# A change to a kernel

A Trainium2 kernel in Tile for eight cores. Each change is traced through the code before it is run; then its result is given, and at the end why.

## The inputs

From the reference program:

~~~python
kernel_name = 'mk_prb_d2_jaxref_r8_cee307'
~~~

The reference program's inputs, by name, type and shape, before any split over the cores:

~~~text
L0_attn_x: bfloat16 [8, 512, 128]
L0_attn_W_DKV: bfloat16 [128, 32]
L0_attn_W_UK: bfloat16 [32, 128]
L0_attn_W_UV: bfloat16 [32, 128]
L0_attn_W_UQ: bfloat16 [128, 128]
L0_attn_W_O: bfloat16 [128, 128]
L0_ffn_w_gate: bfloat16 [352, 128]
L0_ffn_w_up: bfloat16 [352, 128]
L0_ffn_w_down: bfloat16 [128, 352]
L1_attn_qkv_w: bfloat16 [384, 128]
L1_attn_qkv_b: bfloat16 [384]
L1_attn_out_w: bfloat16 [128, 128]
L1_attn_out_b: bfloat16 [128]
L1_attn_decay_alpha: bfloat16 [16]
L1_ffn_Wg: bfloat16 [128, 32]
L1_ffn_W1: bfloat16 [32, 128, 128]
L1_ffn_b1: bfloat16 [32, 128]
L1_ffn_W2: bfloat16 [32, 128, 128]
L1_ffn_b2: bfloat16 [32, 128]
~~~

## The kernel

This version passes the check below.

~~~python
import numpy as np
import ml_dtypes
import concourse.bass as bass
from concourse import mybir
F = mybir.ActivationFunctionType
A = mybir.AluOpType
X = mybir.AxisListType.X
E = mybir.EngineType
BF = mybir.dt.bfloat16
F16 = mybir.dt.float16
F32 = mybir.dt.float32
U16 = mybir.dt.uint16
U32 = mybir.dt.uint32
I32 = mybir.dt.int32
BOUND0 = 64.0
BOUND1 = 30.0
def input_shard_spec():
    ax8 = ("core_a", "core_b", "hbm")
    return {"L0_attn_x": (ax8, None, None), "L0_ffn_w_gate": (ax8, None), "L0_ffn_w_up": (ax8, None), "L0_ffn_w_down": (ax8, None)}
def kernel(tc, ins, outs):
    nc = tc.nc
    V, S, G, T = nc.vector, nc.scalar, nc.gpsimd, nc.tensor
    ISQ = float(1.0 / np.sqrt(8.0))
    p = np.arange(128)
    bf = ml_dtypes.bfloat16
    c_id = nc.inline_tensor(np.eye(128).astype(np.float16), name="c_id")
    cb_np = np.zeros((128, 400), np.float32)
    cb_np[:, 0:128] = np.eye(128)
    cb_np[:, 128:256] = np.where(p[:, None] > p[None, :], -30000.0, 0.0)
    cb_np[:, 256:272] = p[:, None] // 8 == np.arange(16)[None, :]
    cb_np[:, 272:400] = 1.0
    c_cb = nc.inline_tensor(cb_np.astype(bf), name="c_cb")
    misc = np.zeros((128, 96), np.float32)
    for j in range(4):
        misc[:, j] = p // 8 % 4 == j
    misc[:, 4] = -p
    misc[:, 5] = -(128 - p)
    for d in (1, 2, 3):
        misc[:, 5 + d] = -(128 * d - p)
        misc[:, 8 + d] = -(p + 128 * (d - 1))
    misc[:, 12:16] = -0.5
    misc[:, 16:48] = np.arange(32)[None, :]
    misc[:, 48:64] = 1.0
    misc[:, 64:80] = p[:, None] // 8 == np.arange(16)[None, :]
    c_misc = nc.inline_tensor(misc, name="c_misc")
    c_dist = nc.inline_tensor(np.abs(p[:, None] - p[None, :]).astype(np.float32), name="c_dist")
    qi = p[:, None, None] + 128 * np.arange(4)[None, :, None]
    ki = np.arange(512)[None, None, :]
    c_mask4 = nc.inline_tensor(np.where(ki > qi, -1e30, 0.0).astype(np.float32), name="c_mask4")
    c_dist4 = nc.inline_tensor(np.abs(ki - qi).astype(np.float32), name="c_dist4")
    with (
        tc.sbuf_pool(name="cst", bufs=1) as cst,
        tc.sbuf_pool(name="wk", bufs=2) as wk,
        tc.sbuf_pool(name="wk1", bufs=1) as wk1,
        tc.sbuf_pool(name="pp", bufs=4) as pp,
        tc.sbuf_pool(name="pP", bufs=6) as pP,
        tc.psum_pool(name="psS", bufs=2) as psS,
        tc.psum_pool(name="psC", bufs=1) as psC,
        tc.psum_pool(name="psM", bufs=3) as psM,
        tc.tile_pool(name="dr", bufs=1, space=bass.MemoryType.DRAM) as dr,
    ):
        def ct(shape, dt, name):
            return cst.tile(shape, dt, name=name)
        def mm(shape, dt=F32):
            return psM.tile(shape, dt, name="mm", tag="mm")
        def load(dst, src, eng=None):
            (eng or nc.sync).dma_start(out=dst, in_=src)
        def sload(dst, src):
            nc.scalar.dma_start(out=dst, in_=src)
        nhalf = ct([128, 4], F32, "nhalf")
        x = ct([128, 4, 128], BF, "x")
        abc = ct([128, 16], BF, "abc")
        ident = ct([128, 128], F16, "ident")
        wgu = ct([88, 128], BF, "wgu")
        wdn = ct([16, 352], BF, "wdn")
        wdkv = ct([128, 32], BF, "wdkv")
        wuq = ct([128, 128], BF, "wuq")
        wukv = ct([32, 2, 128], BF, "wukv")
        ms = ct([128, 96], F32, "ms")
        cb = ct([128, 400], BF, "cb")
        dist = ct([128, 128], F32, "dist")
        wo = ct([128, 128], BF, "wo")
        qkvw = ct([128, 3, 128], BF, "qkvw")
        qkb = ct([128, 2], BF, "qkb")
        vb = ct([128, 128], BF, "vb")
        outw = ct([128, 128], BF, "outw")
        outb = ct([128, 128], BF, "outb")
        wg = ct([128, 32], BF, "wg")
        b2 = ct([32, 128], BF, "b2")
        b1p = ct([128, 128], BF, "b1p")
        w1 = ct([128, 32, 128], BF, "w1")
        w2 = ct([128, 32, 128], BF, "w2")
        dum = ct([1, 1], F32, "dum")
        load(x[:], ins["L0_attn_x"][0].rearrange("(n p) d -> p n d", p=128))
        sload(abc[:], ins["L1_attn_decay_alpha"][None, :].to_broadcast([128, 16]))
        load(cb[:], c_cb[:, :])
        sload(dist[:], c_dist[:, :])
        load(wdkv[:], ins["L0_attn_W_DKV"][:, :])
        load(wukv[:, 0], ins["L0_attn_W_UK"][:, :])
        load(wukv[:, 1], ins["L0_attn_W_UV"][:, :])
        load(ident[:], c_id[:, :])
        load(wgu[0:44], ins["L0_ffn_w_gate"][:, :])
        load(wgu[44:88], ins["L0_ffn_w_up"][:, :])
        load(wdn[:], ins["L0_ffn_w_down"][:, :])
        load(wuq[:], ins["L0_attn_W_UQ"][:, :])
        load(ms[:], c_misc[:, :])
        load(wo[:], ins["L0_attn_W_O"][:, :])
        load(qkvw[:], ins["L1_attn_qkv_w"].rearrange("(t o) i -> o t i", o=128))
        load(outb[:], ins["L1_attn_out_b"][None, :].to_broadcast([128, 128]))
        load(qkb[:], ins["L1_attn_qkv_b"][0:256].rearrange("(t o) -> o t", o=128))
        load(vb[:], ins["L1_attn_qkv_b"][256:384][None, :].to_broadcast([128, 128]))
        load(outw[:], ins["L1_attn_out_w"][:, :])
        load(wg[:], ins["L1_ffn_Wg"][:, :])
        load(b2[:], ins["L1_ffn_b2"][:, :])
        V.memset(b1p[:], 0.0)
        load(b1p[0:32], ins["L1_ffn_b1"][:, :])
        for i in range(4):
            load(w1[:, 8 * i:8 * i + 8], ins["L1_ffn_W1"][8 * i:8 * i + 8].rearrange("e d h -> d e h"))
        for i in range(4):
            load(w2[:, 8 * i:8 * i + 8], ins["L1_ffn_W2"][8 * i:8 * i + 8].rearrange("e h d -> h e d"))
        identb, neg, hsel, one_b = cb[:, 0:128], cb[:, 128:256], cb[:, 256:272], cb[0:16, 272:400]
        def layernorm_stats(src, n, name):
            st = wk.tile([128, n, 6], F32, name=name + "st")
            mv = wk.tile([128, n, 2], F32, name=name + "mv")
            for i in range(n):
                V.bn_stats(out=st[:, i], in_=src(i))
            for i in range(n):
                V.bn_aggr(out=mv[:, i], in_=st[:, i])
            rs = wk.tile([128, n], F32, name=name + "rs")
            G.tensor_scalar(out=rs[:], in0=mv[:, :, 1], scalar1=1e-5, scalar2=1.0, op0=A.add, op1=A.mult)
            G.tensor_tensor(out=rs[:], in0=rs[:], in1=nhalf[:, 0:n], op=A.pow)
            return mv, rs
        def guard(qf_, kT_, bound, tag, nm):
            mx2 = wk.tile([16, 2], F32, name="gm" + tag)
            sqs = []
            for t, src in ((0, qf_), (1, kT_)):
                sq = wk.tile([128, 512], BF, name="sq")
                V.tensor_tensor(out=sq[:], in0=src[:], in1=src[:], op=A.mult)
                ph_ = mm([16, 512])
                T.matmul(ph_[:], hsel, sq[:], start=True, stop=True)
                sqs.append(ph_)
            for t in range(2):
                V.tensor_reduce(out=mx2[:, t:t + 1], in_=sqs[t][:], axis=X, op=A.max)
            fl = wk.tile([16, 1], BF, name="gf" + tag)
            V.tensor_scalar(out=fl[:], in0=mx2[:, 0:1], scalar1=mx2[:, 1:2], scalar2=bound * abs(bound), op0=A.mult, op1=A.is_gt)
            pf = mm([128, 1])
            T.matmul(pf[:], one_b, fl[:], start=True, stop=True)
            ok = ct([128, 1], F32, "ok" + tag)
            V.tensor_scalar(out=ok[:], in0=pf[:], scalar1=0.5, scalar2=None, op0=A.is_lt)
            mcols = ms[:, 0:4] if nm == 4 else ms[:, 64:80]
            mko = ct([128, nm], F32, "mko" + tag)
            V.tensor_scalar(out=mko[:], in0=mcols, scalar1=ok[:, 0:1], scalar2=None, op0=A.mult)
            bad = ct([1, 1], I32, "bad" + tag)
            V.tensor_scalar(out=bad[:], in0=ok[0:1], scalar1=0.5, scalar2=None, op0=A.is_lt)
            return ok, bad, mko
        def ctx_T(cxr, src, ok=None):
            ctn = wk.tile([128, 16, 8], F16, name="ctn")
            if ok is None:
                V.tensor_tensor(out=ctn[:], in0=src, in1=cxr.unsqueeze(2).to_broadcast([128, 16, 8]), op=A.mult)
            else:
                V.scalar_tensor_tensor(out=ctn[:], in0=src, scalar=ok, in1=cxr.unsqueeze(2).to_broadcast([128, 16, 8]),
                                       op0=A.mult, op1=A.mult)
            pt = mm([128, 128], F16)
            T.transpose(pt[:], ctn[:].rearrange("p h d -> p (h d)"), ident[:])
            cT_ = wk.tile([128, 128], F16, name="ctxT")
            V.tensor_copy(cT_[:], pt[:])
            return cT_
        def safe_attention(bad, q_, k_, v_of, bias4, coef, wo_, res):
            rv = nc.values_load(bad[:], min_val=0, max_val=1, skip_runtime_bounds_check_because="0/1 flag")
            with tc.If(rv > 0):
                with tc.For_i(0, 4, 1) as qb:
                    qs = bass.ds(qb * 128, 128)
                    bt = wk1.tile([128, 512], F32, name="sbias")
                    load(bt[:], bias4[:, bass.ds(qb, 1)].rearrange("p o k -> p (o k)"))
                    cx = psC.tile([128, 16, 9], F32, name="cx", tag="cx")
                    for h in range(16):
                        r = slice(32 * (h // 4), 32 * (h // 4) + 32)
                        q1 = wk1.tile([128, 128], F16, name="sq1")
                        V.tensor_scalar(out=q1[r], in0=q_[r, qs], scalar1=ms[r, h % 4:h % 4 + 1], scalar2=None, op0=A.mult)
                        ps = psS.tile([128, 512], F32, name="s", tag="s")
                        T.matmul(ps[:], q1[r], k_[r], start=True, stop=True)
                        sc = wk1.tile([128, 512], F32, name="ssc")
                        V.scalar_tensor_tensor(out=sc[:], in0=bt[:], scalar=coef(h), in1=ps[:], op0=A.mult, op1=A.add)
                        m_ = wk1.tile([128, 1], F32, name="sm")
                        V.tensor_reduce(out=m_[:], in_=sc[:], axis=X, op=A.max)
                        V.tensor_scalar(out=m_[:], in0=m_[:], scalar1=-1.0, scalar2=None, op0=A.mult)
                        P = wk1.tile([128, 512], F16, name="sP")
                        S.activation(P[:], sc[:], F.Exp, bias=m_[:, 0:1])
                        pt = mm([128, 4, 128], F16)
                        for kb in range(4):
                            T.transpose(pt[:, kb], P[:, 128 * kb:128 * kb + 128], ident[:])
                        PT = wk1.tile([128, 4, 128], F16, name="sPT")
                        V.tensor_copy(PT[:], pt[:])
                        for kb in range(4):
                            T.matmul(cx[:, h], PT[:, kb], v_of(kb, h), start=h == 0 and kb == 0, stop=h == 15 and kb == 3, skip_group_check=True)
                    rc = wk1.tile([128, 16], F32, name="rc")
                    V.reciprocal(out=rc[:], in_=cx[:, :, 8])
                    cT_ = ctx_T(rc[:], cx[:, :, 0:8])
                    acc = mm([128, 128])
                    T.matmul(acc[:], cT_[:], wo_, start=True, stop=True)
                    rv_ = res[:, bass.ds(qb, 1)].rearrange("p o d -> p (o d)")
                    V.tensor_tensor(out=rv_, in0=acc[:], in1=rv_, op=A.add)
        def qstats(nat, P, n, nb, tag, pre=1.0, tie=False, wp=None):
            wp = wp or wk1
            am = wp.tile([P, n, nb], F32, name="am" + tag)
            V.tensor_reduce(out=am[:], in_=nat, axis=X, op=A.max, apply_absolute_value=True)
            sc = wp.tile([P, n, nb], F32, name="sc" + tag)
            V.tensor_scalar(out=sc[:], in0=am[:], scalar1=pre / 6.0, scalar2=1e-12, op0=A.mult, op1=A.max)
            r = wp.tile([P, n, nb], F32, name="r" + tag)
            V.tensor_scalar(out=r[:], in0=sc[:], scalar1=(1.0 + 2.0 ** -22 if tie else 1.0) / pre, scalar2=None, op0=A.mult)
            sh = wp.tile([P, n, nb], F16, name="sh" + tag)
            V.tensor_copy(sh[:], sc[:])
            V.reciprocal(out=r[:], in_=r[:])
            return r, sh
        def qscale(src, st, P, n, nb, tag, f32=True, tt=None, wp=None):
            wp = wp or wk1
            xs = wp.tile([P, n, 16, nb], F32 if f32 else F16, name="xs" + tag)
            (tt or V).tensor_tensor(out=xs[:], in0=src, in1=st[0][:].unsqueeze(2).to_broadcast([P, n, 16, nb]), op=A.mult)
            return xs
        def qround(xs, st, P, n, nb, out, tag, f32=True, tt=None, wp=None):
            wp = wp or wk1
            tt = tt or V
            D_, I_, M_, C_ = (F32, I32, 0x7F800000, 1.5 * 2.0 ** 22) if f32 else (F16, U16, 0x7C00, 768.0)
            e = wp.tile([P, n, 16, nb], D_, name="e" + tag)
            V.tensor_scalar(out=e[:].bitcast(I_), in0=xs[:].bitcast(I_), scalar1=M_, scalar2=None, op0=A.bitwise_and)
            V.tensor_scalar(out=e[:], in0=e[:], scalar1=1.0, scalar2=C_, op0=A.max, op1=A.mult)
            tt.tensor_tensor(out=xs[:], in0=xs[:], in1=e[:], op=A.add)
            tt.tensor_tensor(out=xs[:], in0=xs[:], in1=e[:], op=A.subtract)
            tt.tensor_tensor(out=out, in0=xs[:], in1=st[1][:].unsqueeze(2).to_broadcast([P, n, 16, nb]), op=A.mult)
        CH = ((0, 128), (128, 128), (256, 96))
        x1 = ct([128, 4, 128], F32, "x1")
        x1b = ct([128, 4, 128], F32, "x1b")
        xr = ct([128, 4, 128], F32, "xr")
        va = ct([128, 4, 16, 9], F16, "va")
        va1 = ct([128, 4, 16, 9], F32, "va1")
        qm = ct([128, 16, 512], F16, "qm")
        kT = ct([128, 512], F16, "kT")
        qf = ct([128, 512], F16, "qf")
        minew = ct([128, 136], F16, "minew")
        everyw = ct([128, 8, 136], F16, "everyw")
        xqT = ct([128, 512], F16, "xqT")
        dtab = ct([128, 16, 128], BF, "dtab")
        tab = ct([128, 8, 16], F32, "tab")
        al = ct([128, 16], F32, "al")
        nal = ct([128, 16], F32, "nal")
        targ = ct([128, 8, 16], F32, "targ")
        ax = ct([128, 16], F32, "ax")
        def attn0(qb, cx=None, part=slice(None)):
            first = cx is None
            if first:
                cx = psC.tile([128, 16, 9], F32, name="cx", tag="cx")
            units = [(kb, gp) for kb in range(qb, -1, -1) for gp in range(2)]
            for kb, gp in units[part]:
                ps = psS.tile([128, 2, 4, 128], F32, name="s", tag="s")
                for gi in range(2):
                    g = 2 * gp + gi
                    r = slice(32 * g, 32 * g + 32)
                    T.matmul(ps[:, gi], kT[r, 128 * kb:128 * kb + 128], qm[r, 0:4, 128 * qb:128 * qb + 128], start=True, stop=True)
                P = pP.tile([128, 2, 4, 128], BF, name="P", tag="P")
                S.activation(P[:], ps[:], F.Exp)
                if kb == qb:
                    G.affine_select(out=P[:], in_=P[:], pattern=[[0, 2], [0, 4], [1, 128]], compare_op=A.is_ge, fill=0.0, base=0, channel_multiplier=-1)
                for gi in range(2):
                    for j in range(4):
                        h = 4 * (2 * gp + gi) + j
                        T.matmul(cx[:, h], P[:, gi, j], va[:, kb, h], start=first, stop=(kb, gp, gi, j) == (0, 1, 1, 3), skip_group_check=True)
                        first = False
            return cx
        hh2 = {}
        def ffn_gate(i):
            if i % 2 == 0:
                hh2[0] = wk.tile([128, 2, 16, 22], F32, name="hh")
            pg = mm([128, 22, 16])
            T.matmul(pg[:].rearrange("p b j -> p (b j)"), xqT[:, 128 * i:128 * i + 128], everyw[:, :, 0:44], start=True, stop=True)
            pu = mm([128, 22, 16])
            T.matmul(pu[:].rearrange("p b j -> p (b j)"), xqT[:, 128 * i:128 * i + 128], everyw[:, :, 44:88], start=True, stop=True)
            th = wk.tile([128, 22, 16], F32, name="th")
            S.activation(th[:], pg[:], F.Tanh, scale=0.5)
            return hh2[0], th, pg, pu
        def ffn_h(i, g_):
            hh, th, pg, pu = g_
            h1 = wk.tile([128, 22, 16], F32, name="h1")
            V.scalar_tensor_tensor(out=h1[:], in0=th[:], scalar=1.0, in1=pg[:], op0=A.add, op1=A.mult)
            V.tensor_tensor(out=hh[:, i % 2].rearrange("p j b -> p b j"), in0=h1[:], in1=pu[:], op=A.mult)
        def ffn_quant(hh):
            hq = wk.tile([128, 2, 16, 22], F16, name="hq")
            st = qstats(hh[:].rearrange("p n j b -> p n b j"), 128, 2, 22, "h", pre=0.5, wp=wk)
            xs = qscale(hh[:], st, 128, 2, 22, "h", f32=False, wp=wk)
            qround(xs, st, 128, 2, 22, hq[:], "h", f32=False, wp=wk)
            return hq
        def ffn_hT(hq):
            res = []
            for k_ in range(2):
                hf = hq[:, k_].rearrange("p j b -> p (j b)")
                pt = mm([128, 3, 128], F16)
                for c, (o, w) in enumerate(CH):
                    T.transpose(pt[0:w, c], hf[:, o:o + w], ident[:])
                hT = pp.tile([128, 3, 128], F16, name="hT", tag="hT")
                V.tensor_copy(hT[:, 0:2], pt[:, 0:2])
                V.tensor_copy(hT[0:96, 2], pt[0:96, 2])
                res.append(hT)
            return res
        def out0(i, cx, _):
            rc = wk.tile([128, 16], F32, name="rc")
            V.reciprocal(out=rc[:], in_=cx[:, :, 8])
            cT_ = ctx_T(rc[:], cx[:, :, 0:8], ok0[:, 0:1])
            return cT_
        def x1_of(i, cT_, hT):
            acc = mm([128, 128])
            for c, (o, w) in enumerate(CH):
                T.matmul(acc[:], hT[0:w, c], everyw[0:w, :, 88 + 16 * c:104 + 16 * c], start=c == 0, stop=False)
            T.matmul(acc[:], cT_[:], wo[:], start=False, stop=True)
            V.tensor_tensor(out=x1[:, i], in0=acc[:], in1=xr[:, i], op=A.add)
            G.tensor_tensor(out=x1b[:, i], in0=x1[:, i], in1=outb[:], op=A.add)
        xn2T = ct([128, 512], F16, "xn2T")
        def ln2_stats(i0):
            return layernorm_stats(lambda i: x1[:, i0 + i], 2, "l1")
        def ln2_apply(i0, mr):
            for k_ in range(2):
                i = i0 + k_
                xn2 = wk.tile([128, 128], F16, name="xn2")
                V.tensor_scalar(out=xn2[:], in0=x1[:, i], scalar1=mr[0][:, k_, 0:1], scalar2=mr[1][:, k_:k_ + 1], op0=A.subtract, op1=A.mult)
                pt = mm([128, 128], F16)
                T.transpose(pt[:], xn2[:], ident[:])
                V.tensor_copy(xn2T[:, 128 * i:128 * i + 128], pt[:])
        hg = ct([128, 4, 32, 128], BF, "hg")
        def moe1(i):
            for e8 in range(4):
                ph = psS.tile([128, 2, 4, 128], F32, name="s", tag="s")
                for gi in range(2):
                    e0 = 8 * e8 + 4 * gi
                    for k_ in range(4):
                        T.matmul(ph[:, gi, k_], w1[:, e0 + k_], xn2T[:, 128 * i:128 * i + 128], start=k_ == 0, stop=False, skip_group_check=True)
                    T.matmul(ph[:, gi], b1p[:], identb[:, e0:e0 + 4].unsqueeze(2).to_broadcast([128, 4, 128]), start=False, stop=True, skip_group_check=True)
                S.activation(hg[:, i, 8 * e8:8 * e8 + 8].rearrange("p (a b) t -> p a b t", a=2), ph[:], F.Gelu)
        wqkvT = ct([128, 3, 128], BF, "wqkvT")
        outwT = ct([128, 128], BF, "outwT")
        with tc.manual_schedule(engines={E.Activation, E.DVE, E.Pool}):
            G.memset(nhalf[:], -0.5)
            G.memset(va[:], 1.0)
            G.memset(va1[:], 1.0)
            V.memset(dum[:], 0.0)
            V.memset(minew[:, 88:136], 0.0)
            S.activation(dum[:], dum[:], F.Exp)
            S.activation(ax[:], abc[:], F.Abs)
            S.activation(ax[:], ax[:], F.Exp, scale=-1.0)
            S.activation(ax[:], ax[:], F.Ln, bias=1.0)
            mv, rs = layernorm_stats(lambda i: x[:, i], 4, "l0")
            pw = mm([32, 128], BF)
            T.transpose(pw[:], wdkv[:], identb)
            wdT_ = wk1.tile([32, 128], BF, name="wdT_")
            V.tensor_copy(wdT_[:], pw[:])
            pw2 = mm([128, 256])
            T.matmul(pw2[:], wdT_[:], wukv[:].rearrange("p a b -> p (a b)"), start=True, stop=True)
            wkv = wk1.tile([128, 256], F16, name="wkv")
            V.tensor_copy(wkv[:], pw2[:])
            V.scalar_tensor_tensor(out=al[:], in0=abc[:], scalar=0.0, in1=ax[:], op0=A.max, op1=A.add)
            V.tensor_scalar(out=nal[:], in0=al[:], scalar1=-1.0, scalar2=None, op0=A.mult)
            xn = wk1.tile([128, 4, 128], F16, name="xn")
            xnT = wk1.tile([128, 512], F16, name="xnT")
            pt = mm([128, 512], F16)
            for i in range(4):
                V.tensor_scalar(out=xn[:, i], in0=x[:, i], scalar1=mv[:, i, 0:1], scalar2=rs[:, i:i + 1], op0=A.subtract, op1=A.mult)
                T.transpose(pt[:, 128 * i:128 * i + 128], xn[:, i], ident[:])
            for h in range(8):
                S.activation(dtab[:, h], dist[:], F.Exp, scale=nal[:, h:h + 1])
            wgn = wgu[:].rearrange("p (n b j) -> p n b j", n=1, j=16)
            stg = qstats(wgn, 88, 1, 8, "wg", tie=True)
            V.tensor_copy(xnT[:], pt[:])
            xsg = qscale(wgn.rearrange("p n b j -> p n j b"), stg, 88, 1, 8, "wg", tt=G)
            pk = mm([128, 512])
            T.matmul(pk[:], wkv[:, 0:128], xnT[:], start=True, stop=True)
            S.copy(kT[:], pk[:])
            pq = mm([128, 512])
            T.matmul(pq[:], wuq[:], xnT[:], start=True, stop=True)
            wdnn = wdn[:].rearrange("p (n b j) -> p n b j", n=1, j=16)
            std = qstats(wdnn, 16, 1, 22, "wd", tie=True)
            xsd = qscale(wdnn.rearrange("p n b j -> p n j b"), std, 16, 1, 22, "wd", tt=G)
            V.tensor_scalar(out=qf[:], in0=pq[:], scalar1=ISQ, scalar2=None, op0=A.mult)
            pv = mm([128, 4, 128])
            for i in range(4):
                T.matmul(pv[:, i], xnT[:, 128 * i:128 * i + 128], wkv[:, 128:256], start=True, stop=True)
            S.copy(va[:, :, :, 0:8], pv[:].rearrange("p n (h d) -> p n h d", d=8))
            ok0, bad0, mko0 = guard(qf, kT, BOUND0, "0", 4)
            for h in range(8, 16):
                S.activation(dtab[:, h], dist[:], F.Exp, scale=nal[:, h:h + 1])
            for j in range(4):
                V.tensor_scalar(out=qm[:, j], in0=qf[:], scalar1=mko0[:, j:j + 1], scalar2=None, op0=A.mult)
            G.tensor_copy(xr[:], x[:])
            safe_attention(bad0, qf, kT, lambda kb, h: va[:, kb, h], c_mask4, lambda h: ms[:, 48:49], wo[:], xr)
            cx0 = attn0(0)
            wgq = wk1.tile([88, 1, 16, 8], F16, name="wgq")
            qround(xsg, stg, 88, 1, 8, wgq[:], "wg", tt=G)
            wdq = wk1.tile([16, 1, 16, 22], F16, name="wdq")
            qround(xsd, std, 16, 1, 22, wdq[:], "wd", tt=G)
            xnf = wk1.tile([128, 4, 16, 8], F32, name="xnf")
            for i in range(4):
                V.tensor_scalar(out=xnf[:, i].rearrange("p j b -> p b j"), in0=x[:, i].rearrange("p (b j) -> p b j", j=16),
                                scalar1=mv[:, i, 0:1], scalar2=rs[:, i:i + 1], op0=A.subtract, op1=A.mult)
            xq = wk1.tile([128, 4, 16, 8], F16, name="xq")
            stx = qstats(xnf[:].rearrange("p n j b -> p n b j"), 128, 4, 8, "x")
            xsx = qscale(xnf[:], stx, 128, 4, 8, "x")
            cx1 = attn0(1)
            pw = mm([128, 88], F16)
            T.transpose(pw[:], wgq[:, 0].rearrange("p j b -> p (j b)"), ident[0:88, 0:88])
            pw1 = mm([128, 48], F16)
            for c, (o, w) in enumerate(CH):
                T.transpose(pw1[0:w, 16 * c:16 * c + 16], wdq[:, 0].rearrange("p j b -> p (j b)")[:, o:o + w], ident[0:16, 0:16])
            V.tensor_copy(minew[:, 0:88], pw[:])
            V.tensor_copy(minew[:, 88:120], pw1[:, 0:32])
            V.tensor_copy(minew[0:96, 120:136], pw1[0:96, 32:48])
            with tc.collective(replica_groups=[list(range(8))], shared_outs=[everyw[:]], sems=1) as cc:
                (recv,) = cc.sems
                cc.remote_dma_broadcast_einops(everyw[:], minew[:], remote_sem=recv, repeat="R p f -> S p R f")
                cc.wait_inc(recv, 16, acquire=[everyw[:]])
            qround(xsx, stx, 128, 4, 8, xq[:], "x")
            c0 = out0(0, cx0, None)
            pt2 = mm([128, 512], F16)
            for i in range(4):
                T.transpose(pt2[:, 128 * i:128 * i + 128], xq[:, i].rearrange("p j b -> p (j b)"), ident[:])
            V.tensor_copy(xqT[:], pt2[:])
            g0 = ffn_gate(0)
            ffn_h(0, g0)
            g1 = ffn_gate(1)
            ffn_h(1, g1)
            c1 = out0(1, cx1, None)
            cx2 = attn0(2)
            hq = ffn_quant(g0[0])
            hTa, hTb = ffn_hT(hq)
            x1_of(0, c0, hTa)
            x1_of(1, c1, hTb)
            mr = ln2_stats(0)
            c2 = out0(2, cx2, None)
            ln2_apply(0, mr)
            cx3 = attn0(3, None, slice(0, 4))
            g2 = ffn_gate(2)
            ffn_h(2, g2)
            g3 = ffn_gate(3)
            ffn_h(3, g3)
            cx3 = attn0(3, cx3, slice(4, 8))
            V.tensor_tensor(out=targ[:], in0=ms[:, 4:12].unsqueeze(2).to_broadcast([128, 8, 16]),
                            in1=al[:].unsqueeze(1).to_broadcast([128, 8, 16]), op=A.mult)
            S.activation(tab[:], targ[:], F.Exp)
            hq = ffn_quant(g2[0])
            c3 = out0(3, cx3, None)
            hTc, hTd = ffn_hT(hq)
            x1_of(2, c2, hTc)
            x1_of(3, c3, hTd)
            mr = ln2_stats(2)
            pw = mm([128, 3, 128], BF)
            for t in range(3):
                T.transpose(pw[:, t], qkvw[:, t], identb)
            V.tensor_copy(wqkvT[:], pw[:])
            pw = mm([128, 128], BF)
            T.transpose(pw[:], outw[:], identb)
            V.tensor_copy(outwT[:], pw[:])
            ln2_apply(2, mr)
            moe1(0)
            moe1(1)
            pq = mm([128, 512])
            T.matmul(pq[:], wqkvT[:, 0], xn2T[:], start=True, stop=True)
            qf1 = ct([128, 512], F16, "qf1")
            qkbf = ct([128, 2], F32, "qkbf")
            V.tensor_copy(qkbf[:], qkb[:])
            V.tensor_scalar(out=qf1[:], in0=pq[:], scalar1=qkbf[:, 0:1], scalar2=ISQ, op0=A.add, op1=A.mult)
            pk = mm([128, 512])
            T.matmul(pk[:], wqkvT[:, 1], xn2T[:], start=True, stop=True)
            kT1 = ct([128, 512], F16, "kT1")
            V.tensor_scalar(out=kT1[:], in0=pk[:], scalar1=qkbf[:, 1:2], scalar2=None, op0=A.add)
            pl = mm([128, 4, 32])
            for i in range(4):
                T.matmul(pl[:, i], xn2T[:, 128 * i:128 * i + 128], wg[:], start=True, stop=True)
            lg = ct([128, 4, 32], F32, "lg")
            V.tensor_copy(lg[:], pl[:])
            mx = ct([128, 4, 8], F32, "mx")
            ix = ct([128, 4, 8], U32, "ix")
            for i in range(4):
                V.max(out=mx[:, i], in_=lg[:, i])
                V.max_index(out=ix[:, i], in_max=mx[:, i], in_values=lg[:, i])
            ixf = ct([128, 4, 2], F32, "ixf")
            V.tensor_copy(ixf[:], ix[:, :, 0:2])
            ld = ct([128, 4, 33], F32, "ld")
            V.tensor_tensor(out=ld[:, :, 0:32], in0=lg[:], in1=mx[:, :, 0:1].to_broadcast([128, 4, 32]), op=A.subtract)
            V.tensor_tensor(out=ld[:, :, 32:33], in0=mx[:, :, 1:2], in1=mx[:, :, 0:1], op=A.subtract)
            S.activation(ld[:], ld[:], F.Tanh, scale=0.5)
            den = ct([128, 4, 33], F32, "den")
            V.tensor_scalar(out=den[:], in0=ld[:], scalar1=-1.0, scalar2=1.0, op0=A.mult, op1=A.add)
            V.reciprocal(out=den[:], in_=den[:])
            V.scalar_tensor_tensor(out=ld[:], in0=ld[:], scalar=1.0, in1=den[:], op0=A.add, op1=A.mult)
            zz = ct([128, 4], F32, "zz")
            V.tensor_reduce(out=zz[:], in_=ld[:, :, 0:32], axis=X, op=A.add)
            V.reciprocal(out=zz[:], in_=zz[:])
            pd = ct([128, 4], F32, "pd")
            V.tensor_scalar(out=pd[:], in0=ld[:, :, 32], scalar1=-0.5, scalar2=0.5, op0=A.mult, op1=A.add)
            V.tensor_tensor(out=pd[:], in0=pd[:], in1=zz[:], op=A.mult)
            moe1(2)
            S.activation(pd[:], pd[:], F.Tanh)
            wt = ct([128, 2, 4], F32, "wt")
            V.tensor_scalar(out=wt[:, 0], in0=pd[:], scalar1=0.5, scalar2=0.5, op0=A.mult, op1=A.add)
            V.tensor_scalar(out=wt[:, 1], in0=pd[:], scalar1=-0.5, scalar2=0.5, op0=A.mult, op1=A.add)
            cw = ct([128, 4, 32], F32, "cw")
            cw2 = ct([128, 4, 32], F32, "cw2")
            cwh = ct([128, 4, 32], F16, "cwh")
            io = ms[:, 16:48].unsqueeze(1).to_broadcast([128, 4, 32])
            for k_, dst in ((0, cw), (1, cw2)):
                V.tensor_tensor(out=dst[:], in0=io, in1=ixf[:, :, k_:k_ + 1].to_broadcast([128, 4, 32]), op=A.is_equal)
                V.tensor_tensor(out=dst[:], in0=dst[:], in1=wt[:, k_].unsqueeze(2).to_broadcast([128, 4, 32]), op=A.mult)
            V.tensor_tensor(out=cwh[:], in0=cw[:], in1=cw2[:], op=A.add)
            pcw = mm([32, 512], F16)
            for i in range(4):
                T.transpose(pcw[:, 128 * i:128 * i + 128], cwh[:, i], ident[:])
            cwT = ct([32, 512], BF, "cwT")
            V.tensor_copy(cwT[:], pcw[:])
            dcw = dr.tile([4, 32, 128], BF, name="dcw")
            load(dcw[:, :, :].rearrange("i e t -> e i t"), cwT[:].rearrange("e (i t) -> e i t", i=4))
            crep = []
            for i in range(4):
                cr = wk.tile([128, 32, 128], BF, name="crep")
                for hf_ in range(2):
                    load(cr[:, 16 * hf_:16 * hf_ + 16], dcw[i, 16 * hf_:16 * hf_ + 16, :].unsqueeze(0).to_broadcast([128, 16, 128]))
                crep.append(cr)
            ok1, bad1, mko1 = guard(qf1, kT1, BOUND1, "1", 16)
            for h in range(16):
                (G if h in (6, 7, 14, 15) else V).tensor_scalar(out=qm[:, h], in0=qf1[:], scalar1=mko1[:, h:h + 1], scalar2=1.0, op0=A.mult, op1=A.mult)
            pv = mm([128, 4, 128])
            for i in range(4):
                T.matmul(pv[:, i], xn2T[:, 128 * i:128 * i + 128], wqkvT[:, 2], start=True, stop=True)
            V.tensor_tensor(out=va1[:, :, :, 0:8], in0=pv[:].rearrange("p n (h d) -> p n h d", d=8),
                            in1=vb[:].rearrange("p (h d) -> p h d", d=8).unsqueeze(1).to_broadcast([128, 4, 16, 8]), op=A.add)
            vd = ct([128, 4, 4, 16, 9], BF, "vd")
            for qb in range(4):
                for kb in range(4):
                    if qb == kb:
                        G.tensor_copy(vd[:, kb, qb], va1[:, kb])
                    else:
                        ti = 2 + (qb - kb) - 1 if qb > kb else 5 + (kb - qb) - 1
                        G.tensor_tensor(out=vd[:, kb, qb], in0=va1[:, kb], in1=tab[:, ti].unsqueeze(2).to_broadcast([128, 16, 9]), op=A.mult)
            moe1(3)
            safe_attention(bad1, qf1, kT1, lambda kb, h: vd[:, kb, kb, h], c_dist4, lambda h: nal[:, h:h + 1], outwT[:], x1b)
            accm = mm([128, 4, 128])
            for i in range(4):
                T.matmul(accm[:, i], cwT[:, 128 * i:128 * i + 128], b2[:], start=i == 0, stop=False, skip_group_check=True)
            def hs(i):
                for e8 in range(4):
                    V.tensor_tensor(out=hg[:, i, 8 * e8:8 * e8 + 8], in0=hg[:, i, 8 * e8:8 * e8 + 8], in1=crep[i][:, 8 * e8:8 * e8 + 8], op=A.mult)
            def w2mm(i):
                for e in range(32):
                    T.matmul(accm[:, i], hg[:, i, e], w2[:, e], start=False, stop=e == 31 and i == 3, skip_group_check=True)
            def attn1(qb):
                cx = psC.tile([128, 3, 16, 9], F32, name="cx", tag="cx")
                order = [qb] + [kb for kb in range(4) if kb != qb]
                first = True
                for n_, kb in enumerate(order):
                    for gp in range(2):
                        ps = psS.tile([128, 2, 4, 128], F32, name="s", tag="s")
                        for gi in range(2):
                            g = 2 * gp + gi
                            T.matmul(ps[:, gi], kT1[:, 128 * kb:128 * kb + 128], qm[:, 4 * g:4 * g + 4, 128 * qb:128 * qb + 128], start=True, stop=True)
                        P = pP.tile([128, 2, 4, 128], BF, name="P", tag="P")
                        S.activation(P[:], ps[:], F.Exp)
                        if kb == qb:
                            V.tensor_tensor(out=P[:], in0=P[:], in1=dtab[:, 8 * gp:8 * gp + 8].rearrange("p (a b) q -> p a b q", a=2), op=A.mult)
                        side = 0 if kb < qb else (1 if kb > qb else 2)
                        for gi in range(2):
                            for j in range(4):
                                h = 4 * (2 * gp + gi) + j
                                T.matmul(cx[:, side, h], P[:, gi, j], vd[:, kb, qb, h], start=first,
                                         stop=(n_, gp, gi, j) == (3, 1, 1, 3), skip_group_check=True)
                                first = False
                return cx
            fin = ct([128, 4, 128], BF, "fin")
            def out1(qb, cx):
                tot = wk.tile([128, 16, 9], F32, name="tot")
                t2 = wk.tile([128, 16, 9], F32, name="t2")
                if qb > 0:
                    V.tensor_tensor(out=t2[:], in0=cx[:, 0], in1=tab[:, 0].unsqueeze(2).to_broadcast([128, 16, 9]), op=A.mult)
                    V.tensor_tensor(out=tot[:], in0=cx[:, 2], in1=t2[:], op=A.add)
                if qb < 3:
                    t3 = wk.tile([128, 16, 9], F32, name="t3")
                    V.tensor_tensor(out=t3[:], in0=cx[:, 1], in1=tab[:, 1].unsqueeze(2).to_broadcast([128, 16, 9]), op=A.mult)
                    V.tensor_tensor(out=tot[:], in0=(tot[:] if qb > 0 else cx[:, 2]), in1=t3[:], op=A.add)
                rc = wk.tile([128, 16], F32, name="rc")
                V.reciprocal(out=rc[:], in_=tot[:, :, 8])
                cT_ = ctx_T(rc[:], tot[:, :, 0:8], ok1[:, 0:1])
                acc = mm([128, 128])
                T.matmul(acc[:], cT_[:], outwT[:], start=True, stop=True)
                w2mm(qb)
                V.tensor_tensor(out=x1b[:, qb], in0=accm[:, qb], in1=x1b[:, qb], op=A.add)
                V.tensor_tensor(out=fin[:, qb], in0=acc[:], in1=x1b[:, qb], op=A.add)
            every = ct([128, 4, 8, 128], BF, "every")
            def send(i):
                with tc.collective(replica_groups=[list(range(8))], shared_outs=[every[:, i]], sems=1) as cc:
                    (recv,) = cc.sems
                    cc.remote_dma_broadcast_einops(every[:, i], fin[:, i], remote_sem=recv, repeat="R p f -> S p R f")
                    cc.wait_inc(recv, 16, acquire=[every[:, i]])
                for hf_ in range(2):
                    (nc.scalar if i == 3 and hf_ else nc.sync).dma_start(out=outs[0][4 * hf_:4 * hf_ + 4, 128 * i:128 * i + 128, :].rearrange("r p d -> p r d"), in_=every[:, i, 4 * hf_:4 * hf_ + 4])
            for qb in range(4):
                hs(qb)
                cx = attn1(qb)
                out1(qb, cx)
                send(qb)
~~~

## The check

Each version is built for the chip and then run in the instruction-level simulator with its race detector on. The run must end, and the outputs must be finite and agree with the reference within bounds. A version can fail by a data race, a semaphore race, a deadlock, NaN or inf, wrong values, a read of memory that it has not written, or a refusal by the build. The simulator fills memory that was never written with NaN and refuses most reads of bytes that still belong to an earlier tile. Tile gives a tile its slot at its first write; tiles of one tag take their slots in the order in which the code first writes them, while other ready work may be reordered; a deadlock over slots is found when the kernel is built.

## Change 1, to the kernel above

~~~diff
--- before.py
+++ after.py
@@ -87,10 +87,11 @@
         outb = ct([128, 128], BF, "outb")
         wg = ct([128, 32], BF, "wg")
         b2 = ct([32, 128], BF, "b2")
-        b1p = ct([128, 128], BF, "b1p")
         w1 = ct([128, 32, 128], BF, "w1")
         w2 = ct([128, 32, 128], BF, "w2")
         dum = ct([1, 1], F32, "dum")
+        hg = ct([128, 4, 32, 128], BF, "hg")
+        w1h = w1[:].bitcast(F16)
         load(x[:], ins["L0_attn_x"][0].rearrange("(n p) d -> p n d", p=128))
         sload(abc[:], ins["L1_attn_decay_alpha"][None, :].to_broadcast([128, 16]))
         load(cb[:], c_cb[:, :])
@@ -112,10 +113,12 @@
         load(outw[:], ins["L1_attn_out_w"][:, :])
         load(wg[:], ins["L1_ffn_Wg"][:, :])
         load(b2[:], ins["L1_ffn_b2"][:, :])
-        V.memset(b1p[:], 0.0)
-        load(b1p[0:32], ins["L1_ffn_b1"][:, :])
         for i in range(4):
-            load(w1[:, 8 * i:8 * i + 8], ins["L1_ffn_W1"][8 * i:8 * i + 8].rearrange("e d h -> d e h"))
+            load(w1[0:127, 8 * i:8 * i + 8], ins["L1_ffn_W1"][8 * i:8 * i + 8, 0:127].rearrange("e d h -> d e h"))
+        load(w1[127:128], ins["L1_ffn_b1"][:, :].rearrange("(o e) h -> o e h", o=1))
+        V.memset(hg[:, 0], 0.0)
+        for i in range(2):
+            load(hg[0:127, 0, 16 * i:16 * i + 16], ins["L1_ffn_W1"][16 * i:16 * i + 16, 127:128].rearrange("e o h -> o e h").to_broadcast([127, 16, 128]))
         for i in range(4):
             load(w2[:, 8 * i:8 * i + 8], ins["L1_ffn_W2"][8 * i:8 * i + 8].rearrange("e h d -> h e d"))
         identb, neg, hsel, one_b = cb[:, 0:128], cb[:, 128:256], cb[:, 256:272], cb[0:16, 272:400]
@@ -130,7 +133,7 @@
             G.tensor_scalar(out=rs[:], in0=mv[:, :, 1], scalar1=1e-5, scalar2=1.0, op0=A.add, op1=A.mult)
             G.tensor_tensor(out=rs[:], in0=rs[:], in1=nhalf[:, 0:n], op=A.pow)
             return mv, rs
-        def guard(qf_, kT_, bound, tag, nm):
+        def guard(qf_, kT_, bound, tag, nm, fill=lambda: None):
             mx2 = wk.tile([16, 2], F32, name="gm" + tag)
             sqs = []
             for t, src in ((0, qf_), (1, kT_)):
@@ -139,6 +142,7 @@
                 ph_ = mm([16, 512])
                 T.matmul(ph_[:], hsel, sq[:], start=True, stop=True)
                 sqs.append(ph_)
+            fill()
             for t in range(2):
                 V.tensor_reduce(out=mx2[:, t:t + 1], in_=sqs[t][:], axis=X, op=A.max)
             fl = wk.tile([16, 1], BF, name="gf" + tag)
@@ -217,13 +221,15 @@
             xs = wp.tile([P, n, 16, nb], F32 if f32 else F16, name="xs" + tag)
             (tt or V).tensor_tensor(out=xs[:], in0=src, in1=st[0][:].unsqueeze(2).to_broadcast([P, n, 16, nb]), op=A.mult)
             return xs
-        def qround(xs, st, P, n, nb, out, tag, f32=True, tt=None, wp=None):
+        def qexp(xs, P, n, nb, tag, f32=True, wp=None):
             wp = wp or wk1
-            tt = tt or V
             D_, I_, M_, C_ = (F32, I32, 0x7F800000, 1.5 * 2.0 ** 22) if f32 else (F16, U16, 0x7C00, 768.0)
             e = wp.tile([P, n, 16, nb], D_, name="e" + tag)
             V.tensor_scalar(out=e[:].bitcast(I_), in0=xs[:].bitcast(I_), scalar1=M_, scalar2=None, op0=A.bitwise_and)
             V.tensor_scalar(out=e[:], in0=e[:], scalar1=1.0, scalar2=C_, op0=A.max, op1=A.mult)
+            return e
+        def qround(xs, e, st, P, n, nb, out, tt=None):
+            tt = tt or V
             tt.tensor_tensor(out=xs[:], in0=xs[:], in1=e[:], op=A.add)
             tt.tensor_tensor(out=xs[:], in0=xs[:], in1=e[:], op=A.subtract)
             tt.tensor_tensor(out=out, in0=xs[:], in1=st[1][:].unsqueeze(2).to_broadcast([P, n, 16, nb]), op=A.mult)
@@ -286,7 +292,7 @@
             hq = wk.tile([128, 2, 16, 22], F16, name="hq")
             st = qstats(hh[:].rearrange("p n j b -> p n b j"), 128, 2, 22, "h", pre=0.5, wp=wk)
             xs = qscale(hh[:], st, 128, 2, 22, "h", f32=False, wp=wk)
-            qround(xs, st, 128, 2, 22, hq[:], "h", f32=False, wp=wk)
+            qround(xs, qexp(xs, 128, 2, 22, "h", f32=False, wp=wk), st, 128, 2, 22, hq[:])
             return hq
         def ffn_hT(hq):
             res = []
@@ -315,23 +321,30 @@
         xn2T = ct([128, 512], F16, "xn2T")
         def ln2_stats(i0):
             return layernorm_stats(lambda i: x1[:, i0 + i], 2, "l1")
+        xnm = ct([128, 512], F16, "xnm")
+        xnr = ct([128, 4, 128], F16, "xnr")
         def ln2_apply(i0, mr):
+            xs_ = []
             for k_ in range(2):
                 i = i0 + k_
+                V.tensor_scalar(out=xnr[:, i, 0:127], in0=x1[:, i, 0:127], scalar1=mr[0][:, k_, 0:1], scalar2=mr[1][:, k_:k_ + 1], op0=A.subtract, op1=A.mult)
                 xn2 = wk.tile([128, 128], F16, name="xn2")
                 V.tensor_scalar(out=xn2[:], in0=x1[:, i], scalar1=mr[0][:, k_, 0:1], scalar2=mr[1][:, k_:k_ + 1], op0=A.subtract, op1=A.mult)
-                pt = mm([128, 128], F16)
-                T.transpose(pt[:], xn2[:], ident[:])
-                V.tensor_copy(xn2T[:, 128 * i:128 * i + 128], pt[:])
-        hg = ct([128, 4, 32, 128], BF, "hg")
+                xs_.append(xn2)
+            pt = mm([128, 2, 2, 128], F16)
+            for k_ in range(2):
+                T.transpose(pt[:, 0, k_], xnr[:, i0 + k_], ident[:])
+            for k_ in range(2):
+                T.transpose(pt[:, 1, k_], xs_[k_][:], ident[:])
+            V.tensor_copy(xnm[:, 128 * i0:128 * i0 + 256], pt[:, 0].rearrange("p a b -> p (a b)"))
+            V.tensor_copy(xn2T[:, 128 * i0:128 * i0 + 256], pt[:, 1].rearrange("p a b -> p (a b)"))
         def moe1(i):
             for e8 in range(4):
                 ph = psS.tile([128, 2, 4, 128], F32, name="s", tag="s")
                 for gi in range(2):
                     e0 = 8 * e8 + 4 * gi
                     for k_ in range(4):
-                        T.matmul(ph[:, gi, k_], w1[:, e0 + k_], xn2T[:, 128 * i:128 * i + 128], start=k_ == 0, stop=False, skip_group_check=True)
-                    T.matmul(ph[:, gi], b1p[:], identb[:, e0:e0 + 4].unsqueeze(2).to_broadcast([128, 4, 128]), start=False, stop=True, skip_group_check=True)
+                        T.matmul(ph[:, gi, k_], w1h[:, e0 + k_], xnm[:, 128 * i:128 * i + 128], start=k_ == 0, stop=k_ == 3, skip_group_check=True)
                 S.activation(hg[:, i, 8 * e8:8 * e8 + 8].rearrange("p (a b) t -> p a b t", a=2), ph[:], F.Gelu)
         wqkvT = ct([128, 3, 128], BF, "wqkvT")
         outwT = ct([128, 128], BF, "outwT")
@@ -341,6 +354,7 @@
             G.memset(va1[:], 1.0)
             V.memset(dum[:], 0.0)
             V.memset(minew[:, 88:136], 0.0)
+            G.memset(xnr[:, :, 127:128], 1.0)
             S.activation(dum[:], dum[:], F.Exp)
             S.activation(ax[:], abc[:], F.Abs)
             S.activation(ax[:], ax[:], F.Exp, scale=-1.0)
@@ -381,7 +395,15 @@
             for i in range(4):
                 T.matmul(pv[:, i], xnT[:, 128 * i:128 * i + 128], wkv[:, 128:256], start=True, stop=True)
             S.copy(va[:, :, :, 0:8], pv[:].rearrange("p n (h d) -> p n h d", d=8))
-            ok0, bad0, mko0 = guard(qf, kT, BOUND0, "0", 4)
+            wexp = {}
+            def wfill():
+                wexp["g"] = qexp(xsg, 88, 1, 8, "wg")
+                wexp["d"] = qexp(xsd, 16, 1, 22, "wd")
+            ok0, bad0, mko0 = guard(qf, kT, BOUND0, "0", 4, wfill)
+            wgq = wk1.tile([88, 1, 16, 8], F16, name="wgq")
+            qround(xsg, wexp["g"], stg, 88, 1, 8, wgq[:], tt=G)
+            wdq = wk1.tile([16, 1, 16, 22], F16, name="wdq")
+            qround(xsd, wexp["d"], std, 16, 1, 22, wdq[:], tt=G)
             for h in range(8, 16):
                 S.activation(dtab[:, h], dist[:], F.Exp, scale=nal[:, h:h + 1])
             for j in range(4):
@@ -389,10 +411,6 @@
             G.tensor_copy(xr[:], x[:])
             safe_attention(bad0, qf, kT, lambda kb, h: va[:, kb, h], c_mask4, lambda h: ms[:, 48:49], wo[:], xr)
             cx0 = attn0(0)
-            wgq = wk1.tile([88, 1, 16, 8], F16, name="wgq")
-            qround(xsg, stg, 88, 1, 8, wgq[:], "wg", tt=G)
-            wdq = wk1.tile([16, 1, 16, 22], F16, name="wdq")
-            qround(xsd, std, 16, 1, 22, wdq[:], "wd", tt=G)
             xnf = wk1.tile([128, 4, 16, 8], F32, name="xnf")
             for i in range(4):
                 V.tensor_scalar(out=xnf[:, i].rearrange("p j b -> p b j"), in0=x[:, i].rearrange("p (b j) -> p b j", j=16),
@@ -413,37 +431,48 @@
                 (recv,) = cc.sems
                 cc.remote_dma_broadcast_einops(everyw[:], minew[:], remote_sem=recv, repeat="R p f -> S p R f")
                 cc.wait_inc(recv, 16, acquire=[everyw[:]])
-            qround(xsx, stx, 128, 4, 8, xq[:], "x")
+            qround(xsx, qexp(xsx, 128, 4, 8, "x"), stx, 128, 4, 8, xq[:])
+            pt2 = mm([128, 512], F16)
+            for i in range(4):
+                T.transpose(pt2[:, 128 * i:128 * i + 128], xq[:, i].rearrange("p j b -> p (j b)"), ident[:])
             c0 = out0(0, cx0, None)
-            pt2 = mm([128, 512], F16)
-            for i in range(4):
-                T.transpose(pt2[:, 128 * i:128 * i + 128], xq[:, i].rearrange("p j b -> p (j b)"), ident[:])
             V.tensor_copy(xqT[:], pt2[:])
+            def w1fix(c):
+                G.tensor_tensor(out=w1h[:, 4 * c:4 * c + 4], in0=w1[:, 4 * c:4 * c + 4], in1=hg[:, 0, 4 * c:4 * c + 4], op=A.subtract)
+            w1fix(0)
+            w1fix(1)
             g0 = ffn_gate(0)
             ffn_h(0, g0)
+            cx2 = attn0(2, None, slice(0, 1))
             g1 = ffn_gate(1)
             ffn_h(1, g1)
+            cx2 = attn0(2, cx2, slice(1, 2))
+            g2 = ffn_gate(2)
+            ffn_h(2, g2)
             c1 = out0(1, cx1, None)
-            cx2 = attn0(2)
+            w1fix(2)
+            w1fix(3)
+            cx2 = attn0(2, cx2, slice(2, 4))
+            g3 = ffn_gate(3)
+            ffn_h(3, g3)
+            cx2 = attn0(2, cx2, slice(4, 6))
             hq = ffn_quant(g0[0])
+            c2 = out0(2, cx2, None)
             hTa, hTb = ffn_hT(hq)
+            cx3 = attn0(3, None, slice(0, 4))
+            hq = ffn_quant(g2[0])
             x1_of(0, c0, hTa)
             x1_of(1, c1, hTb)
             mr = ln2_stats(0)
-            c2 = out0(2, cx2, None)
-            ln2_apply(0, mr)
-            cx3 = attn0(3, None, slice(0, 4))
-            g2 = ffn_gate(2)
-            ffn_h(2, g2)
-            g3 = ffn_gate(3)
-            ffn_h(3, g3)
             cx3 = attn0(3, cx3, slice(4, 8))
+            for c in range(4, 8):
+                w1fix(c)
             V.tensor_tensor(out=targ[:], in0=ms[:, 4:12].unsqueeze(2).to_broadcast([128, 8, 16]),
                             in1=al[:].unsqueeze(1).to_broadcast([128, 8, 16]), op=A.mult)
             S.activation(tab[:], targ[:], F.Exp)
-            hq = ffn_quant(g2[0])
+            hTc, hTd = ffn_hT(hq)
+            ln2_apply(0, mr)
             c3 = out0(3, cx3, None)
-            hTc, hTd = ffn_hT(hq)
             x1_of(2, c2, hTc)
             x1_of(3, c3, hTd)
             mr = ln2_stats(2)
@@ -467,6 +496,23 @@
             T.matmul(pk[:], wqkvT[:, 1], xn2T[:], start=True, stop=True)
             kT1 = ct([128, 512], F16, "kT1")
             V.tensor_scalar(out=kT1[:], in0=pk[:], scalar1=qkbf[:, 1:2], scalar2=None, op0=A.add)
+            ok1, bad1, mko1 = guard(qf1, kT1, BOUND1, "1", 16)
+            for h in range(16):
+                (G if h in (6, 7, 14, 15) else V).tensor_scalar(out=qm[:, h], in0=qf1[:], scalar1=mko1[:, h:h + 1], scalar2=1.0, op0=A.mult, op1=A.mult)
+            pv = mm([128, 4, 128])
+            for i in range(4):
+                T.matmul(pv[:, i], xn2T[:, 128 * i:128 * i + 128], wqkvT[:, 2], start=True, stop=True)
+            V.tensor_tensor(out=va1[:, :, :, 0:8], in0=pv[:].rearrange("p n (h d) -> p n h d", d=8),
+                            in1=vb[:].rearrange("p (h d) -> p h d", d=8).unsqueeze(1).to_broadcast([128, 4, 16, 8]), op=A.add)
+            vd = ct([128, 4, 4, 16, 9], BF, "vd")
+            for qb in range(4):
+                for kb in range(4):
+                    if qb == kb:
+                        G.tensor_copy(vd[:, kb, qb], va1[:, kb])
+                    else:
+                        ti = 2 + (qb - kb) - 1 if qb > kb else 5 + (kb - qb) - 1
+                        G.tensor_tensor(out=vd[:, kb, qb], in0=va1[:, kb], in1=tab[:, ti].unsqueeze(2).to_broadcast([128, 16, 9]), op=A.mult)
+            moe1(2)
             pl = mm([128, 4, 32])
             for i in range(4):
                 T.matmul(pl[:, i], xn2T[:, 128 * i:128 * i + 128], wg[:], start=True, stop=True)
@@ -493,7 +539,6 @@
             pd = ct([128, 4], F32, "pd")
             V.tensor_scalar(out=pd[:], in0=ld[:, :, 32], scalar1=-0.5, scalar2=0.5, op0=A.mult, op1=A.add)
             V.tensor_tensor(out=pd[:], in0=pd[:], in1=zz[:], op=A.mult)
-            moe1(2)
             S.activation(pd[:], pd[:], F.Tanh)
             wt = ct([128, 2, 4], F32, "wt")
             V.tensor_scalar(out=wt[:, 0], in0=pd[:], scalar1=0.5, scalar2=0.5, op0=A.mult, op1=A.add)
@@ -519,22 +564,6 @@
                 for hf_ in range(2):
                     load(cr[:, 16 * hf_:16 * hf_ + 16], dcw[i, 16 * hf_:16 * hf_ + 16, :].unsqueeze(0).to_broadcast([128, 16, 128]))
                 crep.append(cr)
-            ok1, bad1, mko1 = guard(qf1, kT1, BOUND1, "1", 16)
-            for h in range(16):
-                (G if h in (6, 7, 14, 15) else V).tensor_scalar(out=qm[:, h], in0=qf1[:], scalar1=mko1[:, h:h + 1], scalar2=1.0, op0=A.mult, op1=A.mult)
-            pv = mm([128, 4, 128])
-            for i in range(4):
-                T.matmul(pv[:, i], xn2T[:, 128 * i:128 * i + 128], wqkvT[:, 2], start=True, stop=True)
-            V.tensor_tensor(out=va1[:, :, :, 0:8], in0=pv[:].rearrange("p n (h d) -> p n h d", d=8),
-                            in1=vb[:].rearrange("p (h d) -> p h d", d=8).unsqueeze(1).to_broadcast([128, 4, 16, 8]), op=A.add)
-            vd = ct([128, 4, 4, 16, 9], BF, "vd")
-            for qb in range(4):
-                for kb in range(4):
-                    if qb == kb:
-                        G.tensor_copy(vd[:, kb, qb], va1[:, kb])
-                    else:
-                        ti = 2 + (qb - kb) - 1 if qb > kb else 5 + (kb - qb) - 1
-                        G.tensor_tensor(out=vd[:, kb, qb], in0=va1[:, kb], in1=tab[:, ti].unsqueeze(2).to_broadcast([128, 16, 9]), op=A.mult)
             moe1(3)
             safe_attention(bad1, qf1, kT1, lambda kb, h: vd[:, kb, kb, h], c_dist4, lambda h: nal[:, h:h + 1], outwT[:], x1b)
             accm = mm([128, 4, 128])
~~~

### Trace

1. The diff, hunk by hunk.
- `b1p` goes; `hg` [128,4,32,128] BF moves up; `w1h` is an F16 view of `w1`.
- `w1` rows 0:127 come from W1 and row 127 from b1; `hg[:, 0]` is zeroed and its rows 0:127 receive W1's row 127, broadcast.
- `guard` gains `fill()` between its `hsel` matmuls and its reduces.
- `qround` splits into `qexp` and `qround`; `ffn_quant` follows.
- `ln2_apply` adds `xnm`, `xnr` and one joint PSUM tile `pt` [128,2,2,128] F16; `moe1` uses `w1h`, `xnm` and no bias matmul.
- `G.memset(xnr[:, :, 127:128], 1.0)` is added.
- Weight rounding (`wgq`, `wdq`) moves ahead of `safe_attention`.
- The middle section is reordered: `pt2` before `c0`, `w1fix(0..7)` added, `attn0(2)` cut into slices 0:1, 1:2, 2:4, 4:6, gates 2 and 3 earlier, `c2` before `ffn_hT`. Tags: `mm`, `s`, `P`, `cx`, `ctxT`, `hT`, `hh`, `hq`.
- The second guard, `qm`, `va1`, `vd` and `moe1(2)` move ahead of the router block.

2. Weight view. Are there unwritten bytes behind `w1h`? `w1[0:127]` is written by four loads of 8 experts, and `w1[127:128]` by one load covering all 32. `w1fix(c)` covers experts 4c to 4c+3, so c = 0..7 reaches 31: first `[0:4]`, middle `[16:20]`, last `[28:32]`. It reads `w1` and `hg[:, 0]`, whose row 127 is 0 from `V.memset(hg[:, 0], 0.0)`, so the bias row survives. Both dtypes are 2 bytes, so each element is rewritten at its own address. Pool touches only SBUF here. Closed by coverage.

3. Does the algebra hold? The normalised row sums to about zero over 128 features, so xn[127] = -sum of the others, and sum over d<127 of xn[d]*(W1[d]-W1[127]) equals the full product. `xnr[:, i, 127]` is 1.0, and after transposition it multiplies row 127, the bias. `ln2_apply` writes columns 0:127 only, so the ones stay. `xn2T` still holds all 128 features for qkv and the router. Values hold up to rounding.

4. `moe1` groups: `start=k_ == 0`, `stop=k_ == 3`, four disjoint 128-column outputs in one 2 KiB bank. The first clears the bank's bits, the later ones find clear bits and overwrite, as the Trainium skill's PSUM page describes. Closed.

5. `hg[:, 0]` serves as scratch, then `moe1(0)` overwrites it. All eight `w1fix` calls precede `moe1(0)` in the code, and the tile accesses are tracked, so the Gelu writes follow the subtractions' reads. Closed.

6. `guard` with `fill`: two `mm` slots hold `ph_`, and `qexp` takes no PSUM. `pf` is the third slot. The exponent tiles `ewg` and `ewd` are read by the Pool `qround` right afterwards; `xsg` and `xsd` were written on Pool earlier. No cycle.

7. `cx` has one slot. `cx2`'s first matmul must follow `out0(1)`, which reads `cx1`. Before that on DVE stand `ffn_h(0)`, `ffn_h(1)`, `ffn_h(2)`; on Activation, the tanh calls and the exps of units 0 and 1. Those exps need `P` slots: six in all, two used by `attn0(0)` and four by `attn0(1)`; units 0 and 1 reuse the two from `attn0(0)`, whose matmuls finish early. So `out0(1)` is reachable. `mm` rotates among `pt2`, `c0`'s `pt`, `pg`/`pu`; each is drained by the DVE line that follows. Closed.

8. `hh` has two slots for pairs (0,1) and (2,3); `hq` two; `hT` four in `pp`. All suffice.

9. `ctxT`: does `wk`, with `bufs=2`, hold enough? `ctx_T` makes `cT_ = wk.tile([128, 128], F16, name="ctxT")` and writes it by `V.tensor_copy(cT_[:], pt[:])`. A returned tile lives until `T.matmul(acc[:], cT_[:], wo[:], start=False, stop=True)` in `x1_of`. In the old order: `c0`, `c1`, then `ffn_hT`, `x1_of(0, c0, hTa)`, `x1_of(1, c1, hTb)`, then `c2`; never more than two live.

10. The new order is `c0 = out0(0, ...)`, `c1 = out0(1, ...)`, `hq = ffn_quant(g0[0])`, `c2 = out0(2, cx2, None)`, `hTa, hTb = ffn_hT(hq)`, ..., `x1_of(0, c0, hTa)`. By slot: `c0` takes one, `c1` the other (the tile from `safe_attention` is finished with by then). `c2`'s copy needs a third and must wait for `c0`'s release, which comes after `x1_of(0)`'s last matmul.

11. Can that matmul run without DVE passing `c2`? The accumulation in `acc` begins with `T.matmul(acc[:], hT[0:w, c], ...)`, with `start=c == 0`, so it needs `hTa`. `hTa` is filled by `V.tensor_copy(hT[:, 0:2], pt[:, 0:2])` in `ffn_hT`, which stands after `c2`'s copy. This section lies under `tc.manual_schedule(engines={E.Activation, E.DVE, E.Pool})`, so DVE keeps the written order. The PE may be reordered, but the `wo` matmul with `start=False` cannot precede its accumulation's opening one.

12. The cycle: `c2`'s DVE copy waits for `c0`'s slot; the slot waits for `x1_of(0)`; `x1_of(0)` waits for `hTa`; `hTa`'s DVE copy stands behind `c2`'s copy. Could another slot or tag break it? The same name and the same line create all four tiles, so they share one tag with two slots. Nothing breaks it.

13. Remaining: the moved guard, `vd` and `moe1(2)` blocks read `qf1`, `kT1`, `tab`, `vb`, `xn2T`, all written earlier. `cwT` and `dcw` keep their order. Space grows by about 2 KiB per partition for `xnm` and `xnr`, while `b1p` goes. No fault.

14. Weighing: the arithmetic, the PSUM groups and the scratch reuse hold. The `ctxT` rotation of step 12 is a certain cycle on any schedule that keeps DVE in written order, and slot deadlocks are found at build time, before any value is computed. The forecast is a deadlock over the two `ctxT` slots at `c2`.

Verdict before the run: it deadlocks (chance of passing: 4 in 100).

### Result

The version deadlocked.

~~~text
concourse.bass_interp.DeadlockException: Deadlock detected!
Tile ctxT_1012 (needed by I-1013, InstTensorCopy from kernel.py::170) is waiting for a slot of tag 'ctxT' (without tag= or offset=, a tile's tag is its name) of pool 'wk' (bufs=2); all of that tag's slots are held by ctxT_854, ctxT_923.
If the tiles on a line above must be live at the same time, raise bufs= for their tag or give some of them another tag.
Core 0, ins I-1019, InstTensorCopy from kernel.py::305 deadlocked waiting for instruction I-1013, InstTensorCopy from kernel.py::170 to start in instruction I-1019
Core 0, ins I-1020, InstTensorCopy from kernel.py::306 deadlocked waiting for instruction I-1019, InstTensorCopy from kernel.py::305 to start in instruction I-1020
Core 0, ins I-1026, InstTensorCopy from kernel.py::305 deadlocked waiting for instruction I-1019, InstTensorCopy from kernel.py::305 to start in instruction I-1026
Core 0, ins I-1026, InstTensorCopy from kernel.py::305 deadlocked waiting for instruction I-1020, InstTensorCopy from kernel.py::306 to start in instruction I-1026
Core 0, ins I-1027, InstTensorCopy from kernel.py::306 deadlocked waiting for instruction I-1026, InstTensorCopy from kernel.py::305 to start in instruction I-1027
Core 0, ins I-1085, InstTensorReduce from kernel.py::210 deadlocked waiting for instruction I-1027, InstTensorCopy from kernel.py::306 to start in instruction I-1085
Core 0, ins I-1087, InstTensorScalarPtr from kernel.py::212 deadlocked waiting for instruction I-1085, InstTensorReduce from kernel.py::210 to complete in instruction I-1087
Core 0, ins I-1089, InstTensorScalarPtr from kernel.py::214 deadlocked waiting for instruction I-1087, InstTensorScalarPtr from kernel.py::212 to complete in instruction I-1089
Core 0, ins I-1091, InstTensorCopy from kernel.py
~~~

## Trying a fix

Step 12 found this fault: ctxT_1012 is c2's tile, the two holders ctxT_854 and ctxT_923 are those of c0 and c1, and I-1019 is the hT copy behind I-1013. A third slot is needed; pool pp has four and keeps the new order.

~~~diff
--- before.py
+++ after.py
@@ -167,5 +167,5 @@
             pt = mm([128, 128], F16)
             T.transpose(pt[:], ctn[:].rearrange("p h d -> p (h d)"), ident[:])
-            cT_ = wk.tile([128, 128], F16, name="ctxT")
+            cT_ = pp.tile([128, 128], F16, name="ctxT", tag="ctxT")
             V.tensor_copy(cT_[:], pt[:])
             return cT_
~~~

At most c0, c1 and c2 are live together, and c3 comes after the last reads of c0 and c1, so four slots suffice. The tag is separate from hT and adds 512 bytes per partition, where room remains. The mm tiles behind c2 are each drained by a DVE line that can now run. The main remaining risk is a fault in the reordered later section, or in the rewritten expert arithmetic, that the build failure hid. Chance of passing: 85 in 100.

The patched version passed the check.

The pass confirms the cause and shows that the rest of change 1 holds for the check; the patched version was not run on a chip. The patch cures the fault, keeps the new order and adds no wait. It gives up 512 bytes per partition. Moving `c2` below `ffn_hT` would be another place to mend, untested here, and would give up that part of the reordering.

## Why change 1 failed

The rule that decides the case is stated in the message: a tile without `tag=` or `offset=` takes its name as its tag, and all tiles of that tag share that tag's `bufs` slots. `manual_schedule` names DVE, so the order of the copies holds as written.

In the passing kernel both `x1_of(0, c0, hTa)` and `x1_of(1, c1, hTb)` stood before `c2`, so at most two of these tiles lived together.

On a chip. The build stops while the instructions are being ordered, so no program exists and nothing reaches a chip.

The trace in hindsight. No printed result speaks against the trace's finding, and steps 10 to 12 decided it. The pass of the patched version, which changes only the pool and the tag of `cT_`, settles for the check the doubts closed in steps 2 to 8 and 13: the `w1h` rewrite, the folded bias, the scratch use of `hg[:, 0]`, the `cx`, `mm`, `hh` and `hq` slots, and the moved guard and `vd` blocks. No run tested any of these alone.

To carry over. When a reordering moves the creation of a tagged tile ahead of the consumers of its earlier siblings, count the siblings still live against `bufs`, and check whether their release depends on work queued behind the new tile's first write on an engine kept in written order.
